# A change to a kernel

A Trainium2 kernel in Tile for eight cores. Each change is traced through the code before it is run; then its result is given, and at the end why.

## The inputs

From the reference program:

~~~python
kernel_name = 'mk_cond_resid_d4_seqx_r2_5446cb'
~~~

The reference program's inputs, by name, type and shape, before any split over the cores:

~~~text
x: bfloat16 [32, 128, 2048]
cond_128: bfloat16 [32, 128]
fside_S_0: bfloat16 [128]
L0_cond_weight: bfloat16 [128, 32, 9]
L0_cond_c_weight: bfloat16 [128, 128]
L1_cond_W0: bfloat16 [128, 128]
L1_cond_b0: bfloat16 [128]
L1_cond_W1: bfloat16 [128, 128]
L1_cond_b1: bfloat16 [128]
L1_cond_W2: bfloat16 [128, 8]
L1_cond_b2: bfloat16 [8]
L1_cond_weight: bfloat16 [8, 128, 128, 1]
L1_cond_bias_k: bfloat16 [8, 128]
L2_cond_W0: bfloat16 [128, 128]
L2_cond_b0: bfloat16 [128]
L2_cond_W1: bfloat16 [128, 128]
L2_cond_b1: bfloat16 [128]
L2_cond_W2: bfloat16 [128, 8]
L2_cond_b2: bfloat16 [8]
L2_cond_weight: bfloat16 [8, 128, 128, 1]
L2_cond_bias_k: bfloat16 [8, 128]
L3_cond_weight: bfloat16 [128, 32, 9]
L3_cond_c_weight: bfloat16 [128, 128]
~~~

## The kernel

This version passes the check below.

~~~python
from concourse import mybir
from concourse.libnrt import PhysicalAddress, logical_to_physical_core_id
import concourse.replica_groups as rg
BF = mybir.dt.bfloat16
F32 = mybir.dt.float32
ACT = mybir.ActivationFunctionType
ALU = mybir.AluOpType
AX = mybir.AxisListType
XA = 104
Z_CUTS = [0, 102, 307, 512]
JOBS = [(0, Z_CUTS[k], Z_CUTS[k + 1]) for k in range(3)] + [(b, lo, hi) for b in (1, 2, 3) for lo, hi in ((0, 255), (255, 512))]
ENG = mybir.EngineType
def input_shard_spec():
    b = ("core_a", "core_b", "hbm")
    return {"x": (b, None, None), "cond_128": (b, None)}
def kernel(tc, ins, outs):
    nc = tc.nc
    out = outs[0]
    NB = 4
    with (
        tc.sbuf_pool(name="const", bufs=1) as cp,
        tc.sbuf_pool(name="work", bufs=2) as wp,
        tc.psum_pool(name="pss", bufs=3) as pss,
        tc.psum_pool(name="psm", bufs=5) as psm,
        nc.allow_non_contiguous_dma(reason="small transposed loads"),
    ):
      with tc.manual_schedule(engines={ENG.PE, ENG.DVE, ENG.Activation, ENG.Pool, ENG.SP}):
        V_, A_ = "V", "A"
        cT = cp.tile([128, NB], BF, name="cT")
        W0 = [cp.tile([128, 128], BF, name=f"W0_{l}") for l in (0, 1)]
        W1 = [cp.tile([128, 128], BF, name=f"W1_{l}") for l in (0, 1)]
        KW = [cp.tile([128, 8, 128], BF, name=f"KW_{l}") for l in (0, 1)]
        br0 = [cp.tile([1, 128], BF, name=f"br0_{l}") for l in (0, 1)]
        br1 = [cp.tile([1, 128], BF, name=f"br1_{l}") for l in (0, 1)]
        bk = [cp.tile([128, 128], BF, name=f"bk_{l}") for l in (0, 1)]
        W2 = cp.tile([128, 2, 8], BF, name="W2")
        br2 = cp.tile([1, 2, 8], BF, name="br2")
        craw = [cp.tile([128, 288], BF, name=f"craw{i}") for i in range(2)]
        cw = [cp.tile([128, 128], BF, name=f"cw{i}") for i in range(2)]
        frow = cp.tile([1, 128], BF, name="frow")
        xs = [cp.tile([128, 2048], BF, name=f"x{b}") for b in range(NB)]
        ident = cp.tile([128, 128], BF, name="ident")
        ones = cp.tile([1, 128], BF, name="ones")
        onesm = cp.tile([128, 128], BF, name="onesm")
        warm = cp.tile([128, 512], BF, name="warm")
        dummy = cp.tile([128, 8], F32, name="dummy")
        wpad = [cp.tile([128, 16, 32], BF, name=f"wpad{i}") for i in range(2)]
        E = cp.tile([128, 2, 4, 16], BF, name="E")
        xp = [cp.tile([128, 4, 514], BF, name=f"xp{i}") for i in range(2)]
        x3 = [cp.tile([128, 4, 514], BF, name=f"x3{i}") for i in range(2)]
        yt = [cp.tile([128, 4, 512], BF, name=f"y{i}") for i in range(2)]
        eyes = cp.tile([128, 32], BF, name="eyes")
        R = cp.tile([128, 16], BF, name="R")
        own = cp.tile([128, 8], F32, name="own")
        irep = cp.tile([128, 4, 128], BF, name="irep")
        TT = [cp.tile([128, 12, 128], BF, name=f"TT{i}") for i in range(2)]
        VB = cp.tile([128, 8], F32, name="VB")
        Z = [cp.tile([128, 2048], BF, name=f"z{b}") for b in range(NB)]
        L = lambda l, n: ins[f"L{l + 1}_cond_{n}"]
        def load(eng, t, s):
            eng.dma_start(out=t, in_=s)
        nc.vector.memset(ident[:], 0.0)
        nc.vector.memset(warm[:], 0.0)
        nc.vector.memset(dummy[:], 0.0)
        nc.scalar.activation(out=dummy[:, 0:4], in_=dummy[:, 4:8], func=ACT.Gelu)
        for l in (0, 1):
            load(nc.gpsimd, br0[l][:], L(l, "b0")[:].unsqueeze(0))
        for l in (0, 1):
            load(nc.gpsimd, br1[l][:], L(l, "b1")[:].unsqueeze(0))
        for l in (0, 1):
            load(nc.gpsimd, br2[:, l, :], L(l, "b2")[:].unsqueeze(0))
        nc.vector.memset(ones[:], 1.0)
        nc.vector.memset(onesm[:], 1.0)
        for i in (0, 1):
            nc.vector.memset(wpad[i][:], 0.0)
            nc.vector.memset(bk[i][:], 0.0)
        nc.gpsimd.affine_select(out=ident[:], in_=ident[:], compare_op=ALU.not_equal, fill=1.0, base=0,
                                pattern=[[-1, 128]], channel_multiplier=1)
        load(nc.gpsimd, frow[:], ins["fside_S_0"][:].unsqueeze(0))
        for l in (0, 1):
            load(nc.gpsimd, bk[l][0:128:16, :], L(l, "bias_k")[:, :])
        load(nc.sync, cT[:], ins["cond_128"][:, :].rearrange("b d -> d b"))
        for l in (0, 1):
            load(nc.sync, W0[l][:], L(l, "W0")[:, :])
        for l in (0, 1):
            load(nc.sync, W1[l][:], L(l, "W1")[:, :])
        for l in (0, 1):
            load(nc.sync, W2[:, l, :], L(l, "W2")[:, :])
        load(nc.sync, craw[0][:], ins["L0_cond_weight"][:, :, :].rearrange("o i t -> o (i t)"))
        load(nc.sync, xs[0][:, 0:4 * XA], ins["x"][0, :, 0:4 * XA])
        for l in (0, 1):
            load(nc.sync, KW[l][:], L(l, "weight")[:, :, :, :].rearrange("k (r j) i one -> (k r) j (i one)", j=8))
        load(nc.sync, cw[0][:], ins["L0_cond_c_weight"][:, :])
        load(nc.sync, craw[1][:], ins["L3_cond_weight"][:, :, :].rearrange("o i t -> o (i t)"))
        load(nc.sync, cw[1][:], ins["L3_cond_c_weight"][:, :])
        load(nc.sync, xs[0][:, 4 * XA:2048], ins["x"][0, :, 4 * XA:2048])
        for b in (1, 2, 3):
            load(nc.sync, xs[b][:], ins["x"][b])
        for t in xp + x3:
            nc.vector.memset(t[:, :, 0:514:513], 0.0)
        with nc.allow_low_precision("exact 0/1 sum"):
            nc.vector.reduce_sum(out=eyes[:], in_=ident[:].rearrange("p (g i) -> p i g", g=4), axis=AX.X)
        def evac(e, o, i, bias=None):
            if e == V_:
                if bias is None:
                    nc.vector.tensor_copy(out=o, in_=i)
                else:
                    nc.vector.tensor_scalar(out=o, in0=i, scalar1=bias, scalar2=None, op0=ALU.add)
            elif bias is None:
                nc.scalar.copy(out=o, in_=i)
            else:
                nc.scalar.activation(out=o, in_=i, func=ACT.Identity, bias=bias)
        def fill_a(i):
            nc.vector.tensor_copy(out=wpad[i][:, 3:12, :], in_=craw[i][:].rearrange("o (i t) -> o t i", t=9))
        def fill_b(i):
            nc.vector.tensor_tensor(out=wpad[i][:, 7, :], in0=wpad[i][:, 7, :], in1=eyes[:], op=ALU.add)
        def toeplitz_mm(i, s4):
            ps = psm.tile([128, 512], F32, name="ps_m")
            for s in range(4):
                si = 4 * s4 + s
                nc.tensor.matmul(ps[:, 128 * s:128 * s + 128], lhsT=wpad[i][:, si:si + 4, :], rhs=ident[:],
                                 start=True, stop=True)
            return ps
        def toeplitz_evac(i, s4, ps, e):
            evac(e, TT[i][:, 4 * s4:4 * s4 + 4, :], ps[:].rearrange("p (a b) -> p a b", a=4))
        cwT = [cp.tile([128, 128], BF, name=f"cwT{i}") for i in (0, 1)]
        def context_mm(i):
            ps = psm.tile([128, 512], F32, name="ps_m")
            nc.tensor.matmul(ps[:, 0:128], lhsT=cw[i][:], rhs=ident[:], start=True, stop=True)
            return ps
        def context_evac(i, ps, e):
            evac(e, cwT[i][:], ps[:, 0:128])
        def context(i):
            context_fin(i, context_acc(i))
        def context_acc(i):
            ps2 = psm.tile([128, 512], F32, name="ps_m")
            nc.tensor.matmul(ps2[:, 0:4], lhsT=cwT[i][:], rhs=cT[:], start=True, stop=False)
            nc.tensor.matmul(ps2[:, 0:4], lhsT=frow[:], rhs=ones[:, 0:4], start=False, stop=True)
            return ps2
        def context_fin(i, ps2):
            nc.vector.tensor_copy(out=VB[:, 4 * i:4 * i + 4], in_=ps2[:, 0:4])
        def groups(n):
            k = 4 if n <= 128 else 2 if n <= 256 else 1
            return [list(range(s, s + k)) for s in range(0, 4, k)]
        def conv(b, i, src, dst, m0, m1, engs, gs):
            n = m1 - m0
            for gi, ql in enumerate(groups(n)):
                if gi not in gs:
                    continue
                ps = psm.tile([128, 512], F32, name="ps_m")
                for s, q in enumerate(ql):
                    for j in (-1, 0, 1):
                        for g in range(4):
                            sl = slice(32 * g, 32 * g + 32)
                            nc.tensor.matmul(ps[sl, s * n:s * n + n], lhsT=TT[i][:, 4 * j - q + 7, sl],
                                             rhs=src[:, g, 1 + m0 + j:1 + m1 + j], start=(j == -1), stop=(j == 1))
                evac(engs[gi % len(engs)], dst[:, ql[0]:ql[-1] + 1, m0:m1],
                     ps[:, 0:len(ql) * n].rearrange("p (q m) -> p q m", m=n), bias=VB[:, 4 * i + b:4 * i + b + 1])
        def stage_0(b, m0, m1, engs, gs=range(4)):
            conv(b, 0, xp[b % 2], yt[b % 2], m0, m1, engs, gs)
        def stage_3(b, m0, m1, engs, gs=range(4)):
            conv(b, 1, x3[b % 2], Z[b][:].rearrange("c (m q) -> c q m", q=4), m0, m1, engs, gs)
        def quads(w, src, a0, a1, gs=range(4)):
            n = a1 - a0
            for gi, gl in enumerate(groups(n)):
                if gi not in gs:
                    continue
                ps = psm.tile([128, 512], F32, name="ps_m")
                for s, g in enumerate(gl):
                    for p in range(4):
                        nc.tensor.matmul(ps[32 * p:32 * p + 32, s * n:s * n + n], lhsT=w[:, 32 * g:32 * g + 32],
                                         rhs=src[:, p, a0:a1], start=True, stop=True)
                yield gl, ps
        def stage_T(b, a0, a1, engs, gs=range(4)):
            n = a1 - a0
            for gi, (gl, ps) in enumerate(quads(ident, xs[b][:].rearrange("c (m p) -> c p m", p=4), a0, a1, gs)):
                evac(engs[gi % len(engs)], xp[b % 2][:, gl[0]:gl[-1] + 1, 1 + a0:1 + a1],
                     ps[:, 0:len(gl) * n].rearrange("p (g m) -> p g m", m=n))
        def stage_M(b, a0, a1, engs):
            n = a1 - a0
            for gi, (gl, ps) in enumerate(quads(MT[:, b, :], yt[b % 2], a0, a1)):
                e = engs[gi % len(engs)]
                if e == V_ and len(gl) > 1:
                    nc.vector.tensor_tensor(
                        out=x3[b % 2][:, gl[0]:gl[-1] + 1, 1 + a0:1 + a1],
                        in0=ps[:, 0:len(gl) * n].rearrange("p (g m) -> p g m", m=n),
                        in1=U[:, b, gl[0]:gl[-1] + 1].unsqueeze(2).to_broadcast([128, len(gl), n]), op=ALU.add)
                else:
                    for s, g in enumerate(gl):
                        evac(e, x3[b % 2][:, g, 1 + a0:1 + a1], ps[:, s * n:s * n + n], bias=U[:, b, g:g + 1])
        N1T = cp.tile([128, 4, 128], BF, name="N1T")
        A2T = cp.tile([128, 4, 128], BF, name="A2T")
        N1 = cp.tile([128, 4, 128], BF, name="N1")
        MT = cp.tile([128, 4, 128], BF, name="MT")
        UN = cp.tile([128, 4], BF, name="UN")
        U = cp.tile([128, 4, 4], F32, name="U")
        PA = [None, None]
        def maps_mix(l):
            PA[l] = pss.tile([128, 512], F32, name="ps_s")
            for j in range(8):
                nc.tensor.matmul(PA[l][:, 64 * j:64 * j + 64], lhsT=KW[l][:, j, :],
                                 rhs=E[:, l].rearrange("p b r -> p (b r)"), start=True, stop=True)
        def mix(l, b):
            return PA[l][:].rearrange("i (j b r) -> i b r j", j=8, b=4)[:, b]
        split = lambda t: t.rearrange("i (r j) -> i r j", j=8)
        def maps_norm_a(b):
            nc.vector.scalar_tensor_tensor(out=split(N1T[:, b, :]), in0=mix(0, b), scalar=rs[:, b:b + 1],
                                           in1=split(ident[:]), op0=ALU.mult, op1=ALU.add)
        def maps_norm_b(b):
            nc.scalar.activation(out=split(A2T[:, b, :]), in_=mix(1, b), func=ACT.Copy, scale=rs[:, 4 + b:5 + b])
        def maps_turn(b0, b1, e):
            pt = psm.tile([128, 512], F32, name="ps_m")
            n = 128 * (b1 - b0)
            for b in range(b0, b1):
                nc.tensor.matmul(pt[:, 128 * (b - b0):128 * (b - b0) + 128], lhsT=N1T[:, b, :], rhs=ident[:],
                                 start=True, stop=True)
            evac(e, N1[:, b0:b1, :].rearrange("p b i -> p (b i)"), pt[:, 0:n])
        def maps_compose(b0, b1):
            pm = pss.tile([128, 512], F32, name="ps_s")
            pu = psm.tile([128, 512], F32, name="ps_m")
            n = 128 * (b1 - b0)
            for b in range(b0, b1):
                c = slice(128 * (b - b0), 128 * (b - b0) + 128)
                nc.tensor.matmul(pm[:, c], lhsT=N1[:, b, :], rhs=A2T[:, b, :], start=True, stop=False)
                nc.tensor.matmul(pm[:, c], lhsT=N1[:, b, :], rhs=ident[:], start=False, stop=True)
            for b in range(b0, b1):
                nc.tensor.matmul(pu[:, b:b + 1], lhsT=A2T[:, b, :], rhs=abb[:, b:b + 1], start=True, stop=False)
                nc.tensor.matmul(pu[:, b:b + 1], lhsT=ident[:], rhs=abb[:, 4 + b:5 + b], start=False, stop=True)
            nc.vector.tensor_copy(out=MT[:, b0:b1, :].rearrange("p b i -> p (b i)"), in_=pm[:, 0:n])
            nc.vector.tensor_copy(out=UN[:, b0:b1], in_=pu[:, b0:b1])
            return pu
        def maps_u(b0, b1, pu):
            for g in range(4):
                nc.tensor.matmul(pu[:, 16 + 4 * g + b0:16 + 4 * g + b1], lhsT=irep[:, g, :], rhs=UN[:, b0:b1],
                                 start=True, stop=True)
            return lambda: nc.vector.tensor_copy(out=U[:, b0:b1, :].rearrange("p b g -> p g b"),
                                                 in_=pu[:, 16:32].rearrange("p (g b) -> p g b", b=4)[:, :, b0:b1])
        wps = psm.tile([128, 512], F32, name="ps_m")
        def filler(*ns):
            for n in ns:
                nc.tensor.matmul(wps[:, 0:n], lhsT=warm[:, 0:128], rhs=warm[:, 0:n], start=True, stop=True)
        filler(512, 512, 512, 512, 512)
        def mlp_layer(W, br, rhs, name, fill_n):
            ps = pss.tile([128, 512], F32, name="ps_s")
            for l in (0, 1):
                r = rhs[:, 0:4] if rhs.shape[1] == 4 else rhs[:, 4 * l:4 * l + 4]
                nc.tensor.matmul(ps[:, 4 * l:4 * l + 4], lhsT=W[l][:], rhs=r, start=True, stop=False)
                if l == 1:
                    filler(*fill_n)
                nc.tensor.matmul(ps[:, 4 * l:4 * l + 4], lhsT=br[l][:], rhs=ones[:, 0:4], start=False, stop=True)
            h = cp.tile([128, 2, 4], BF, name=name)
            nc.scalar.activation(out=h[:].rearrange("p l b -> p (l b)"), in_=ps[:, 0:8], func=ACT.Gelu)
            return h
        h1 = mlp_layer(W0, br0, cT, "h1", ())
        filler(512)
        h2 = mlp_layer(W1, br1, h1[:].rearrange("p l b -> p (l b)"), "h2", ())
        filler(512)
        nc.scalar.activation(out=dummy[:, 0:4], in_=h2[:, 0, :], func=ACT.Exp)
        hw = cp.tile([128, 2, 4, 8], BF, name="hw")
        nc.vector.tensor_tensor(out=hw[:], in0=h2[:].unsqueeze(3).to_broadcast([128, 2, 4, 8]),
                                in1=W2[:].unsqueeze(2).to_broadcast([128, 2, 4, 8]), op=ALU.mult)
        psl = pss.tile([128, 512], F32, name="ps_s")
        pl3 = psl[:, 0:64].rearrange("p (c k) -> p c k", k=8)
        nc.tensor.matmul(psl[:, 0:64], lhsT=onesm[:], rhs=hw[:].rearrange("p l b k -> p (l b k)"), start=True, stop=False)
        filler(256)
        nc.tensor.matmul(psl[:, 0:64], lhsT=ones[:], rhs=br2[:].unsqueeze(2).to_broadcast([1, 2, 4, 8]),
                         start=False, stop=True)
        fill_a(0)
        with nc.allow_low_precision("exact 0/1 sum"):
            nc.vector.reduce_sum(out=R[:], in_=ident[:].rearrange("p (k r) -> p r k", k=8), axis=AX.X)
        fill_b(0)
        mx = cp.tile([128, 8], F32, name="mx")
        lg = cp.tile([128, 8, 8], F32, name="lg")
        ex = cp.tile([128, 8, 8], F32, name="ex")
        exo = cp.tile([128, 8, 8], F32, name="exo")
        eo = cp.tile([128, 8], F32, name="eo")
        eob = cp.tile([128, 8], BF, name="eob")
        sm = cp.tile([128, 8], F32, name="sm")
        rs = cp.tile([128, 8], F32, name="rs")
        abb = cp.tile([128, 8], BF, name="abb")
        nc.vector.reduce_max(out=mx[:], in_=pl3, axis=AX.X)
        nc.vector.tensor_tensor(out=lg[:], in0=pl3, in1=mx[:].unsqueeze(2).to_broadcast([128, 8, 8]), op=ALU.subtract)
        nc.vector.reduce_sum(out=own[:], in_=ident[:].rearrange("p (k r) -> p k r", k=8), axis=AX.X)
        nc.scalar.activation(out=ex[:], in_=lg[:], func=ACT.Exp)
        nc.vector.tensor_tensor(out=exo[:], in0=ex[:], in1=own[:].unsqueeze(1).to_broadcast([128, 8, 8]), op=ALU.mult)
        nc.vector.reduce_sum(out=sm[:], in_=ex[:], axis=AX.X)
        nc.vector.reduce_sum(out=eo[:], in_=exo[:], axis=AX.X)
        nc.vector.reciprocal(out=rs[:], in_=sm[:])
        nc.vector.tensor_tensor(out=E[:].rearrange("p l b r -> p (l b) r"), in0=eo[:].unsqueeze(2).to_broadcast([128, 8, 16]),
                                in1=R[:].unsqueeze(1).to_broadcast([128, 8, 16]), op=ALU.mult)
        nc.gpsimd.tensor_copy(out=eob[:], in_=eo[:])
        nc.gpsimd.tensor_copy(out=irep[:].rearrange("c g (p o) -> c g p o", p=4),
                              in_=ident[:].rearrange("c (g o) -> c g o", g=4).unsqueeze(2).to_broadcast([128, 4, 4, 32]))
        AV, VA = (A_, V_), (V_, A_)
        Y1 = Z_CUTS[2] + 1
        X1 = Y1 + 1
        stage_T(0, 0, XA, (A_,))
        for s4 in range(3):
            toeplitz_evac(0, s4, toeplitz_mm(0, s4), A_)
        maps_mix(0)
        ps_c0 = context_mm(0)
        maps_mix(1)
        context_evac(0, ps_c0, A_)
        maps_norm_a(0)
        maps_norm_b(0)
        psb = psm.tile([128, 512], F32, name="ps_m")
        for l in (0, 1):
            nc.tensor.matmul(psb[:, 4 * l:4 * l + 4], lhsT=bk[l][:], rhs=eob[:, 4 * l:4 * l + 4], start=True, stop=True)
        ps_c1 = context_mm(1)
        context_evac(1, ps_c1, A_)
        fill_a(1)
        fill_b(1)
        abn = cp.tile([128, 8], F32, name="abn")
        nc.vector.tensor_tensor(out=abn[:], in0=psb[:, 0:8], in1=rs[:], op=ALU.mult)
        nc.vector.tensor_copy(out=abb[:, 0:4], in_=abn[:, 0:4])
        nc.vector.tensor_tensor(out=abb[:, 4:8], in0=abn[:, 0:4], in1=abn[:, 4:8], op=ALU.add)
        maps_turn(0, 1, V_)
        context(0)
        stage_0(0, 0, XA - 1, (A_,))
        pu0 = maps_compose(0, 1)
        toeplitz_evac(1, 0, toeplitz_mm(1, 0), V_)
        toeplitz_evac(1, 1, toeplitz_mm(1, 1), A_)
        toeplitz_evac(1, 2, toeplitz_mm(1, 2), A_)
        u0 = maps_u(0, 1, pu0)
        u0()
        stage_M(0, 0, XA - 1, (V_,))
        context(1)
        stage_T(0, XA, X1, VA)
        stage_3(0, 0, XA - 2, (A_,))
        for b in (1, 2, 3):
            maps_norm_a(b)
            maps_norm_b(b)
        stage_0(0, XA - 1, Y1, VA)
        stage_T(0, X1, 512, VA)
        maps_turn(1, 4, A_)
        stage_T(1, 0, 257, VA, gs=(0, 1))
        stage_M(0, XA - 1, Y1, VA)
        stage_0(0, Y1, 512, VA, gs=(0,))
        stage_3(0, Z_CUTS[1], Z_CUTS[2], AV)
        stage_0(0, Y1, 512, VA, gs=(1,))
        stage_T(1, 0, 257, VA, gs=(2, 3))
        pu1 = maps_compose(1, 4)
        stage_M(0, Y1, 512, VA)
        stage_0(1, 0, 256, AV)
        maps_u(1, 4, pu1)()
        stage_3(0, Z_CUTS[2], 512, AV)
        stage_T(1, 257, 512, VA)
        stage_M(1, 0, 256, VA)
        for b in (1, 2, 3):
            stage_0(b, 256, 512, AV)
            if b == 1:
                stage_T(2, 0, 512, AV, gs=(0, 1))
                stage_3(b, 0, 255, AV)
                stage_T(2, 0, 512, AV, gs=(2, 3))
            else:
                if b == 2:
                    stage_T(3, 0, 512, AV, gs=(2, 3))
                stage_3(b, 0, 255, AV)
            stage_M(b, 256, 512, VA)
            if b < 3:
                stage_0(b + 1, 0, 256, AV)
            if b == 1:
                stage_T(3, 0, 512, AV, gs=(0, 1))
            stage_3(b, 255, 512, AV)
            if b < 3:
                stage_M(b + 1, 0, 256, VA)
        jobs = []
        for b, m0, m1 in JOBS:
            jobs.append((b, 4 * m0, 4 * m1))
        nj = len(jobs)
        GR = ((1,), (2, 3), (4, 5), (6, 7))
        recv = [[cp.tile([128, len(g), c1 - c0], BF, name=f"r{gi}_{j}") for j, (b, c0, c1) in enumerate(jobs)]
                for gi, g in enumerate(GR)]
        slot = lambda r, j: recv[r // 2][j][:, r - GR[r // 2][0], :]
        outr = out.rearrange("(r b) c n -> b c r n", b=NB)
        with tc.collective(replica_groups=[list(range(8))], shared_outs=[t[:] for l in recv for t in l],
                           sems=7 * nj) as cc:
            for arm in tc.SwitchCoreId([mybir.EngineType.Pool, mybir.EngineType.SP], n=128):
                r = arm.logical % 8
                tphys = logical_to_physical_core_id(arm.logical - r)
                pa = PhysicalAddress.from_phys(tphys)
                if r == 0:
                    cc.wait_entry_barrier(synchronizes=[recv[0][0][:]])
                    def store_own(j):
                        b, c0, c1 = jobs[j]
                        nc.sync.dma_start(out=out[b, :, c0:c1], in_=Z[b][:, c0:c1])
                    def store_group(gi, j):
                        b, c0, c1 = jobs[j]
                        g = GR[gi]
                        for q in g:
                            cc.wait_inc(cc.sems[(q - 1) * nj + j], 16 if q < 4 else 8, acquire=[slot(q, j)])
                        nc.sync.dma_start(out=outr[b, :, g[0]:g[-1] + 1, c0:c1], in_=recv[gi][j][:])
                    store_own(0)
                    for j in range(nj):
                        store_group(0, j)
                        store_group(1, j)
                        if j + 1 < nj:
                            store_own(j + 1)
                        store_group(2, j)
                        store_group(3, j)
                else:
                    mask = rg.get_dma_mask_from_physical(arm.pa.phys, tphys)
                    for j, (b, c0, c1) in enumerate(jobs):
                        cc.remote_dma(slot(r, j), Z[b][:, c0:c1], remote_sem=cc.sems[(r - 1) * nj + j],
                                      pid=pa.pnc, routing_id=pa.rid, dma_engine_mask=mask)
~~~

## The check

Each version is built for the chip and then run in the instruction-level simulator with its race detector on. The run must end, and the outputs must be finite and agree with the reference within bounds. A version can fail by a data race, a semaphore race, a deadlock, NaN or inf, wrong values, a read of memory that it has not written, or a refusal by the build. The simulator fills memory that was never written with NaN and refuses most reads of bytes that still belong to an earlier tile. Tile gives a tile its slot at its first write; tiles of one tag take their slots in the order in which the code first writes them, while other ready work may be reordered; a deadlock over slots is found when the kernel is built. The race detector takes semaphore waits and drains, with what follows from them, as order. Queue order serves between TensorE's matmuls and transposes, except in the row-tile case below; on another engine it does not order a compute instruction's write after an earlier compute instruction's read, whatever the distance. It also counts as data races, when nothing orders them, two engines on one PSUM bank and 32-partition quadrant, reads included; two matmuls from different row tiles of one tiling mode into one bank and quadrant; and two Pool instructions in which different Q7 cores both read or both write the same 16 partitions, the cores being counted from each operand's start partition. A wait on an engine's compute instruction covers its earlier compute instructions. Most reads of SBUF or PSUM bytes last written under another tensor's name are refused, padding included.

## Change 1, to the kernel above

~~~diff
--- before.py
+++ after.py
@@ -51,7 +51,6 @@
         yt = [cp.tile([128, 4, 512], BF, name=f"y{i}") for i in range(2)]
         eyes = cp.tile([128, 32], BF, name="eyes")
         R = cp.tile([128, 16], BF, name="R")
-        own = cp.tile([128, 8], F32, name="own")
         irep = cp.tile([128, 4, 128], BF, name="irep")
         TT = [cp.tile([128, 12, 128], BF, name=f"TT{i}") for i in range(2)]
         VB = cp.tile([128, 8], F32, name="VB")
@@ -62,24 +61,24 @@
         nc.vector.memset(ident[:], 0.0)
         nc.vector.memset(warm[:], 0.0)
         nc.vector.memset(dummy[:], 0.0)
+        nc.gpsimd.affine_select(out=ident[:], in_=ident[:], compare_op=ALU.not_equal, fill=1.0, base=0,
+                                pattern=[[-1, 128]], channel_multiplier=1)
+        load(nc.scalar, cT[:], ins["cond_128"][:, :].rearrange("b d -> d b"))
+        for l in (0, 1):
+            load(nc.scalar, br0[l][:], L(l, "b0")[:].unsqueeze(0))
+        load(nc.scalar, br2[:, 1, :], L(1, "b2")[:].unsqueeze(0))
         nc.scalar.activation(out=dummy[:, 0:4], in_=dummy[:, 4:8], func=ACT.Gelu)
         for l in (0, 1):
-            load(nc.gpsimd, br0[l][:], L(l, "b0")[:].unsqueeze(0))
-        for l in (0, 1):
             load(nc.gpsimd, br1[l][:], L(l, "b1")[:].unsqueeze(0))
-        for l in (0, 1):
-            load(nc.gpsimd, br2[:, l, :], L(l, "b2")[:].unsqueeze(0))
+        load(nc.gpsimd, br2[:, 0, :], L(0, "b2")[:].unsqueeze(0))
         nc.vector.memset(ones[:], 1.0)
         nc.vector.memset(onesm[:], 1.0)
         for i in (0, 1):
             nc.vector.memset(wpad[i][:], 0.0)
             nc.vector.memset(bk[i][:], 0.0)
-        nc.gpsimd.affine_select(out=ident[:], in_=ident[:], compare_op=ALU.not_equal, fill=1.0, base=0,
-                                pattern=[[-1, 128]], channel_multiplier=1)
+        for l in (0, 1):
+            load(nc.gpsimd, bk[l][0:128:16, :], L(l, "bias_k")[:, :])
         load(nc.gpsimd, frow[:], ins["fside_S_0"][:].unsqueeze(0))
-        for l in (0, 1):
-            load(nc.gpsimd, bk[l][0:128:16, :], L(l, "bias_k")[:, :])
-        load(nc.sync, cT[:], ins["cond_128"][:, :].rearrange("b d -> d b"))
         for l in (0, 1):
             load(nc.sync, W0[l][:], L(l, "W0")[:, :])
         for l in (0, 1):
@@ -87,12 +86,13 @@
         for l in (0, 1):
             load(nc.sync, W2[:, l, :], L(l, "W2")[:, :])
         load(nc.sync, craw[0][:], ins["L0_cond_weight"][:, :, :].rearrange("o i t -> o (i t)"))
+        kw = lambda l: load(nc.sync, KW[l][:], L(l, "weight")[:, :, :, :].rearrange("k (r j) i one -> (k r) j (i one)", j=8))
+        kw(0)
         load(nc.sync, xs[0][:, 0:4 * XA], ins["x"][0, :, 0:4 * XA])
-        for l in (0, 1):
-            load(nc.sync, KW[l][:], L(l, "weight")[:, :, :, :].rearrange("k (r j) i one -> (k r) j (i one)", j=8))
+        kw(1)
         load(nc.sync, cw[0][:], ins["L0_cond_c_weight"][:, :])
+        load(nc.sync, cw[1][:], ins["L3_cond_c_weight"][:, :])
         load(nc.sync, craw[1][:], ins["L3_cond_weight"][:, :, :].rearrange("o i t -> o (i t)"))
-        load(nc.sync, cw[1][:], ins["L3_cond_c_weight"][:, :])
         load(nc.sync, xs[0][:, 4 * XA:2048], ins["x"][0, :, 4 * XA:2048])
         for b in (1, 2, 3):
             load(nc.sync, xs[b][:], ins["x"][b])
@@ -100,6 +100,7 @@
             nc.vector.memset(t[:, :, 0:514:513], 0.0)
         with nc.allow_low_precision("exact 0/1 sum"):
             nc.vector.reduce_sum(out=eyes[:], in_=ident[:].rearrange("p (g i) -> p i g", g=4), axis=AX.X)
+            nc.vector.reduce_sum(out=R[:], in_=ident[:].rearrange("p (k r) -> p r k", k=8), axis=AX.X)
         def evac(e, o, i, bias=None):
             if e == V_:
                 if bias is None:
@@ -110,41 +111,35 @@
                 nc.scalar.copy(out=o, in_=i)
             else:
                 nc.scalar.activation(out=o, in_=i, func=ACT.Identity, bias=bias)
-        def fill_a(i):
-            nc.vector.tensor_copy(out=wpad[i][:, 3:12, :], in_=craw[i][:].rearrange("o (i t) -> o t i", t=9))
-        def fill_b(i):
-            nc.vector.tensor_tensor(out=wpad[i][:, 7, :], in0=wpad[i][:, 7, :], in1=eyes[:], op=ALU.add)
-        def toeplitz_mm(i, s4):
+        def fill(i, eng):
+            eng.tensor_copy(out=wpad[i][:, 3:12, :], in_=craw[i][:].rearrange("o (i t) -> o t i", t=9))
+            eng.tensor_tensor(out=wpad[i][:, 7, :], in0=wpad[i][:, 7, :], in1=eyes[:], op=ALU.add)
+        def toeplitz(i, q, e):
             ps = psm.tile([128, 512], F32, name="ps_m")
-            for s in range(4):
-                si = 4 * s4 + s
-                nc.tensor.matmul(ps[:, 128 * s:128 * s + 128], lhsT=wpad[i][:, si:si + 4, :], rhs=ident[:],
+            for k in range(3):
+                si = 3 - q + 4 * k
+                nc.tensor.matmul(ps[:, 128 * k:128 * k + 128], lhsT=wpad[i][:, si:si + 4, :], rhs=ident[:],
                                  start=True, stop=True)
-            return ps
-        def toeplitz_evac(i, s4, ps, e):
-            evac(e, TT[i][:, 4 * s4:4 * s4 + 4, :], ps[:].rearrange("p (a b) -> p a b", a=4))
-        cwT = [cp.tile([128, 128], BF, name=f"cwT{i}") for i in (0, 1)]
-        def context_mm(i):
+            evac(e, TT[i][:, 3 - q:12 - q:4, :], ps[:, 0:384].rearrange("p (a b) -> p a b", a=3))
+        cwT = cp.tile([128, 2, 128], BF, name="cwT")
+        def context_turn(e):
             ps = psm.tile([128, 512], F32, name="ps_m")
-            nc.tensor.matmul(ps[:, 0:128], lhsT=cw[i][:], rhs=ident[:], start=True, stop=True)
-            return ps
-        def context_evac(i, ps, e):
-            evac(e, cwT[i][:], ps[:, 0:128])
-        def context(i):
-            context_fin(i, context_acc(i))
-        def context_acc(i):
-            ps2 = psm.tile([128, 512], F32, name="ps_m")
-            nc.tensor.matmul(ps2[:, 0:4], lhsT=cwT[i][:], rhs=cT[:], start=True, stop=False)
-            nc.tensor.matmul(ps2[:, 0:4], lhsT=frow[:], rhs=ones[:, 0:4], start=False, stop=True)
-            return ps2
-        def context_fin(i, ps2):
-            nc.vector.tensor_copy(out=VB[:, 4 * i:4 * i + 4], in_=ps2[:, 0:4])
-        def groups(n):
-            k = 4 if n <= 128 else 2 if n <= 256 else 1
-            return [list(range(s, s + k)) for s in range(0, 4, k)]
+            for i in (0, 1):
+                nc.tensor.matmul(ps[:, 128 * i:128 * i + 128], lhsT=cw[i][:], rhs=ident[:], start=True, stop=True)
+            evac(e, cwT[:].rearrange("d i o -> d (i o)"), ps[:, 0:256])
+        def context_acc():
+            ps = psm.tile([128, 512], F32, name="ps_m")
+            for i in (0, 1):
+                nc.tensor.matmul(ps[:, 4 * i:4 * i + 4], lhsT=cwT[:, i, :], rhs=cT[:], start=True, stop=False)
+                nc.tensor.matmul(ps[:, 4 * i:4 * i + 4], lhsT=frow[:], rhs=ones[:, 0:4], start=False, stop=True)
+            nc.vector.tensor_copy(out=VB[:], in_=ps[:, 0:8])
+        def groups(n, sizes=None):
+            if sizes is None:
+                sizes = (4,) if n <= 128 else (2, 2) if n <= 256 else (1, 1, 1, 1)
+            return [list(range(sum(sizes[:i]), sum(sizes[:i + 1]))) for i in range(len(sizes))]
         def conv(b, i, src, dst, m0, m1, engs, gs):
             n = m1 - m0
-            for gi, ql in enumerate(groups(n)):
+            for gi, ql in enumerate(groups(n, (2, 1, 1) if 128 < n <= 256 else None)):
                 if gi not in gs:
                     continue
                 ps = psm.tile([128, 512], F32, name="ps_m")
@@ -160,9 +155,9 @@
             conv(b, 0, xp[b % 2], yt[b % 2], m0, m1, engs, gs)
         def stage_3(b, m0, m1, engs, gs=range(4)):
             conv(b, 1, x3[b % 2], Z[b][:].rearrange("c (m q) -> c q m", q=4), m0, m1, engs, gs)
-        def quads(w, src, a0, a1, gs=range(4)):
+        def quads(w, src, a0, a1, gs=range(4), sizes=None):
             n = a1 - a0
-            for gi, gl in enumerate(groups(n)):
+            for gi, gl in enumerate(groups(n, sizes)):
                 if gi not in gs:
                     continue
                 ps = psm.tile([128, 512], F32, name="ps_m")
@@ -178,7 +173,7 @@
                      ps[:, 0:len(gl) * n].rearrange("p (g m) -> p g m", m=n))
         def stage_M(b, a0, a1, engs):
             n = a1 - a0
-            for gi, (gl, ps) in enumerate(quads(MT[:, b, :], yt[b % 2], a0, a1)):
+            for gi, (gl, ps) in enumerate(quads(MT[:, b, :], yt[b % 2], a0, a1, sizes=(1, 1, 1, 1) if n > 128 else None)):
                 e = engs[gi % len(engs)]
                 if e == V_ and len(gl) > 1:
                     nc.vector.tensor_tensor(
@@ -239,120 +234,118 @@
         def filler(*ns):
             for n in ns:
                 nc.tensor.matmul(wps[:, 0:n], lhsT=warm[:, 0:128], rhs=warm[:, 0:n], start=True, stop=True)
-        filler(512, 512, 512, 512, 512)
+        filler(512, 512, 512, 256)
         def mlp_layer(W, br, rhs, name, fill_n):
             ps = pss.tile([128, 512], F32, name="ps_s")
             for l in (0, 1):
                 r = rhs[:, 0:4] if rhs.shape[1] == 4 else rhs[:, 4 * l:4 * l + 4]
                 nc.tensor.matmul(ps[:, 4 * l:4 * l + 4], lhsT=W[l][:], rhs=r, start=True, stop=False)
-                if l == 1:
+                if l == 0:
                     filler(*fill_n)
                 nc.tensor.matmul(ps[:, 4 * l:4 * l + 4], lhsT=br[l][:], rhs=ones[:, 0:4], start=False, stop=True)
             h = cp.tile([128, 2, 4], BF, name=name)
             nc.scalar.activation(out=h[:].rearrange("p l b -> p (l b)"), in_=ps[:, 0:8], func=ACT.Gelu)
             return h
-        h1 = mlp_layer(W0, br0, cT, "h1", ())
-        filler(512)
-        h2 = mlp_layer(W1, br1, h1[:].rearrange("p l b -> p (l b)"), "h2", ())
-        filler(512)
+        h1 = mlp_layer(W0, br0, cT, "h1", (256,))
+        filler(384)
+        h2 = mlp_layer(W1, br1, h1[:].rearrange("p l b -> p (l b)"), "h2", (256,))
+        filler(384)
         nc.scalar.activation(out=dummy[:, 0:4], in_=h2[:, 0, :], func=ACT.Exp)
         hw = cp.tile([128, 2, 4, 8], BF, name="hw")
         nc.vector.tensor_tensor(out=hw[:], in0=h2[:].unsqueeze(3).to_broadcast([128, 2, 4, 8]),
                                 in1=W2[:].unsqueeze(2).to_broadcast([128, 2, 4, 8]), op=ALU.mult)
         psl = pss.tile([128, 512], F32, name="ps_s")
-        pl3 = psl[:, 0:64].rearrange("p (c k) -> p c k", k=8)
-        nc.tensor.matmul(psl[:, 0:64], lhsT=onesm[:], rhs=hw[:].rearrange("p l b k -> p (l b k)"), start=True, stop=False)
-        filler(256)
-        nc.tensor.matmul(psl[:, 0:64], lhsT=ones[:], rhs=br2[:].unsqueeze(2).to_broadcast([1, 2, 4, 8]),
+        lv = psl[:, 0:72].rearrange("p (c k) -> p c k", k=9)
+        for l in (0, 1):
+            o = lv[:, 4 * l:4 * l + 4, 8]
+            nc.tensor.matmul(o, lhsT=W2[:, l, :].unsqueeze(2).to_broadcast([128, 8, 16]), rhs=h2[:, l, :], start=True, stop=False)
+            nc.tensor.matmul(o, lhsT=br2[:, l, :].unsqueeze(2).to_broadcast([1, 8, 16]), rhs=ones[:, 0:4], start=False, stop=True)
+        nc.tensor.matmul(lv[:, :, 0:8], lhsT=onesm[:], rhs=hw[:].rearrange("p l b k -> p (l b k)"), start=True, stop=False)
+        nc.tensor.matmul(lv[:, :, 0:8], lhsT=ones[:], rhs=br2[:].unsqueeze(2).to_broadcast([1, 2, 4, 8]),
                          start=False, stop=True)
-        fill_a(0)
-        with nc.allow_low_precision("exact 0/1 sum"):
-            nc.vector.reduce_sum(out=R[:], in_=ident[:].rearrange("p (k r) -> p r k", k=8), axis=AX.X)
-        fill_b(0)
+        filler(512, 256)
         mx = cp.tile([128, 8], F32, name="mx")
-        lg = cp.tile([128, 8, 8], F32, name="lg")
-        ex = cp.tile([128, 8, 8], F32, name="ex")
-        exo = cp.tile([128, 8, 8], F32, name="exo")
-        eo = cp.tile([128, 8], F32, name="eo")
+        lg = cp.tile([128, 8, 9], F32, name="lg")
+        ex = cp.tile([128, 8, 9], F32, name="ex")
         eob = cp.tile([128, 8], BF, name="eob")
         sm = cp.tile([128, 8], F32, name="sm")
         rs = cp.tile([128, 8], F32, name="rs")
         abb = cp.tile([128, 8], BF, name="abb")
-        nc.vector.reduce_max(out=mx[:], in_=pl3, axis=AX.X)
-        nc.vector.tensor_tensor(out=lg[:], in0=pl3, in1=mx[:].unsqueeze(2).to_broadcast([128, 8, 8]), op=ALU.subtract)
-        nc.vector.reduce_sum(out=own[:], in_=ident[:].rearrange("p (k r) -> p k r", k=8), axis=AX.X)
+        nc.vector.reduce_max(out=mx[:], in_=lv[:, :, 0:8], axis=AX.X)
+        nc.vector.tensor_tensor(out=lg[:], in0=lv, in1=mx[:].unsqueeze(2).to_broadcast([128, 8, 9]), op=ALU.subtract)
         nc.scalar.activation(out=ex[:], in_=lg[:], func=ACT.Exp)
-        nc.vector.tensor_tensor(out=exo[:], in0=ex[:], in1=own[:].unsqueeze(1).to_broadcast([128, 8, 8]), op=ALU.mult)
-        nc.vector.reduce_sum(out=sm[:], in_=ex[:], axis=AX.X)
-        nc.vector.reduce_sum(out=eo[:], in_=exo[:], axis=AX.X)
-        nc.vector.reciprocal(out=rs[:], in_=sm[:])
-        nc.vector.tensor_tensor(out=E[:].rearrange("p l b r -> p (l b) r"), in0=eo[:].unsqueeze(2).to_broadcast([128, 8, 16]),
+        fill(0, nc.vector)
+        nc.vector.tensor_tensor(out=E[:].rearrange("p l b r -> p (l b) r"), in0=ex[:, :, 8:9].to_broadcast([128, 8, 16]),
                                 in1=R[:].unsqueeze(1).to_broadcast([128, 8, 16]), op=ALU.mult)
-        nc.gpsimd.tensor_copy(out=eob[:], in_=eo[:])
+        nc.gpsimd.tensor_copy(out=eob[:], in_=ex[:, :, 8])
         nc.gpsimd.tensor_copy(out=irep[:].rearrange("c g (p o) -> c g p o", p=4),
                               in_=ident[:].rearrange("c (g o) -> c g o", g=4).unsqueeze(2).to_broadcast([128, 4, 4, 32]))
+        fill(1, nc.gpsimd)
+        nc.vector.reduce_sum(out=sm[:], in_=ex[:, :, 0:8], axis=AX.X)
+        nc.vector.reciprocal(out=rs[:], in_=sm[:])
         AV, VA = (A_, V_), (V_, A_)
         Y1 = Z_CUTS[2] + 1
         X1 = Y1 + 1
+        toeplitz(0, 0, A_)
+        maps_mix(0)
         stage_T(0, 0, XA, (A_,))
-        for s4 in range(3):
-            toeplitz_evac(0, s4, toeplitz_mm(0, s4), A_)
-        maps_mix(0)
-        ps_c0 = context_mm(0)
+        toeplitz(0, 1, V_)
+        toeplitz(0, 2, A_)
+        maps_norm_a(0)
         maps_mix(1)
-        context_evac(0, ps_c0, A_)
-        maps_norm_a(0)
+        context_turn(A_)
+        toeplitz(0, 3, A_)
+        psb = psm.tile([128, 512], F32, name="ps_m")
+        for l in (0, 1):
+            nc.tensor.matmul(psb[:, 4 * l:4 * l + 4], lhsT=bk[l][:], rhs=eob[:, 4 * l:4 * l + 4], start=True, stop=True)
+        maps_turn(0, 1, V_)
         maps_norm_b(0)
-        psb = psm.tile([128, 512], F32, name="ps_m")
-        for l in (0, 1):
-            nc.tensor.matmul(psb[:, 4 * l:4 * l + 4], lhsT=bk[l][:], rhs=eob[:, 4 * l:4 * l + 4], start=True, stop=True)
-        ps_c1 = context_mm(1)
-        context_evac(1, ps_c1, A_)
-        fill_a(1)
-        fill_b(1)
+        context_acc()
         abn = cp.tile([128, 8], F32, name="abn")
         nc.vector.tensor_tensor(out=abn[:], in0=psb[:, 0:8], in1=rs[:], op=ALU.mult)
         nc.vector.tensor_copy(out=abb[:, 0:4], in_=abn[:, 0:4])
         nc.vector.tensor_tensor(out=abb[:, 4:8], in0=abn[:, 0:4], in1=abn[:, 4:8], op=ALU.add)
-        maps_turn(0, 1, V_)
-        context(0)
         stage_0(0, 0, XA - 1, (A_,))
+        toeplitz(1, 0, V_)
         pu0 = maps_compose(0, 1)
-        toeplitz_evac(1, 0, toeplitz_mm(1, 0), V_)
-        toeplitz_evac(1, 1, toeplitz_mm(1, 1), A_)
-        toeplitz_evac(1, 2, toeplitz_mm(1, 2), A_)
+        toeplitz(1, 1, A_)
         u0 = maps_u(0, 1, pu0)
         u0()
         stage_M(0, 0, XA - 1, (V_,))
-        context(1)
+        toeplitz(1, 2, A_)
+        toeplitz(1, 3, A_)
         stage_T(0, XA, X1, VA)
         stage_3(0, 0, XA - 2, (A_,))
-        for b in (1, 2, 3):
-            maps_norm_a(b)
-            maps_norm_b(b)
+        maps_norm_a(1)
+        maps_norm_b(1)
         stage_0(0, XA - 1, Y1, VA)
         stage_T(0, X1, 512, VA)
-        maps_turn(1, 4, A_)
+        maps_turn(1, 2, A_)
         stage_T(1, 0, 257, VA, gs=(0, 1))
         stage_M(0, XA - 1, Y1, VA)
         stage_0(0, Y1, 512, VA, gs=(0,))
         stage_3(0, Z_CUTS[1], Z_CUTS[2], AV)
-        stage_0(0, Y1, 512, VA, gs=(1,))
+        stage_0(0, Y1, 512, VA, gs=(1, 2))
         stage_T(1, 0, 257, VA, gs=(2, 3))
-        pu1 = maps_compose(1, 4)
+        pu1 = maps_compose(1, 2)
         stage_M(0, Y1, 512, VA)
-        stage_0(1, 0, 256, AV)
-        maps_u(1, 4, pu1)()
+        stage_0(1, 0, 256, AV, gs=(0,))
+        maps_u(1, 2, pu1)()
         stage_3(0, Z_CUTS[2], 512, AV)
+        stage_0(1, 0, 256, AV, gs=(1, 2))
         stage_T(1, 257, 512, VA)
         stage_M(1, 0, 256, VA)
         for b in (1, 2, 3):
-            stage_0(b, 256, 512, AV)
             if b == 1:
-                stage_T(2, 0, 512, AV, gs=(0, 1))
+                stage_0(b, 256, 512, AV, gs=(0,))
                 stage_3(b, 0, 255, AV)
-                stage_T(2, 0, 512, AV, gs=(2, 3))
+                stage_0(b, 256, 512, AV, gs=(1, 2))
+                stage_T(2, 0, 512, AV)
+                for k in (2, 3):
+                    maps_norm_a(k)
+                    maps_norm_b(k)
             else:
+                stage_0(b, 256, 512, AV)
                 if b == 2:
                     stage_T(3, 0, 512, AV, gs=(2, 3))
                 stage_3(b, 0, 255, AV)
@@ -360,8 +353,12 @@
             if b < 3:
                 stage_0(b + 1, 0, 256, AV)
             if b == 1:
+                maps_turn(2, 4, A_)
+            stage_3(b, 255, 512, AV)
+            if b == 1:
+                pu1 = maps_compose(2, 4)
                 stage_T(3, 0, 512, AV, gs=(0, 1))
-            stage_3(b, 255, 512, AV)
+                maps_u(2, 4, pu1)()
             if b < 3:
                 stage_M(b + 1, 0, 256, VA)
         jobs = []
~~~

### Trace

1. Hunks, in order.
- `own` goes.
- `affine_select` on `ident` moves up. `cT`, `br0` and `br2[:, 1]` load on the scalar queue; `br2[:, 0]`, `bk` and `frow` stay on gpsimd.
- The sync loads of `KW` and `cw[1]` are reordered. `R` is computed next to `eyes`.
- `fill(i, eng)` replaces `fill_a`/`fill_b`. `toeplitz(i, q, e)` makes three matmuls per q. `cwT` is one tile, with `context_turn` and `context_acc`.
- `groups` takes sizes: conv (2,1,1), `stage_M` (1,1,1,1).
- Filler widths change. `psl` gets 72 columns viewed as [128,8,9], with column 8 the partition's own logit; `exo` and `eo` go.
- The schedule is reordered. Norm/turn/compose runs for batches (0), (1), (2,3), so `PA` (tag `ps_s`) and `pu1` (tag `ps_m`) live differently.

2. Loads and constants. `ident` is memset before `affine_select`, and both precede the reductions to `eyes` and `R`. `R` sits in the `allow_low_precision` block. `bk[i]` is memset in the loop above its load. The halves of `br2` are separate regions, both loaded before the logit matmuls. `cT` on the Activation queue is a plain, non-casting DMA, which the Trainium skill's DMA page allows on that queue. `own` has no reader left: its only use was `exo`.

3. Is the own-logit column the same quantity? The old `own[p,k]` was 1 where p//16 == k, and `eo` picked exp of logit p//16. Now `lhsT=W2[:, l, :].unsqueeze(2).to_broadcast([128, 8, 16])` has column m = 16k + r holding W2[:, l, k]. Output partition m therefore receives the logit of k = m//16, with rhs `h2[:, l, :]` giving four batch columns. The bias operand is [1,8,16], K = 1, against `ones[:, 0:4]`. Output `lv[:, 4*l:4*l+4, 8]` is columns 8, 17, 26, 35 for l=0 and 44, 53, 62, 71 for l=1. Own logits skip the bf16 rounding of `hw`, a difference of rounding size against the sum in `sm`. The value agrees.

4. Do the accumulation groups in `psl` clobber one another? A `start=True` matmul clears written-bits over the whole bank on each 32-partition quadrant its output touches, as the Trainium skill's PSUM page states. Here each group starts and stops before the next starts: l=0, then l=1, then the 64-column group. Clearing leaves data intact, and no later matmul adds to columns 8, 17 and so on. All 72 columns are written before `lg` reads `lv`. The strided output has 64 elements for 64 in rhs, and TensorE alone touches the bank until `reduce_max`.

5. Downstream of `ex`. `E` takes `ex[:, :, 8:9]` broadcast to [128,8,16] and `R` broadcast to the same shape. `eob` is a gpsimd copy from SBUF, legal. `sm` sums 0:8 only, then `rs`; both stand in the code before `maps_norm_a(0)`.

6. `fill(1, nc.gpsimd)`. The copy writes `wpad[1][:, 3:12, :]`, then the add reads and writes `wpad[1][:, 7, :]`. All operands are SBUF and start at partition 0, so each Q7 core meets only its own 16 partitions. The read-after-write is between two accesses of one tile, for which Tile emits the wait. The memset on vector and the `craw[1]` DMA are tracked the same way.

7. `toeplitz` indices. q=0: si = 3, 7, 11, the last slice 11:15 of 16. q=3: 0, 4, 8. The destination `3 - q:12 - q:4` is 3,7,11 for q=0; 2,6,10 for q=1; 0,4,8 for q=3: three entries for the 384 columns. `conv` reads `4 * j - q + 7`, the same three. All four q of `TT[0]` precede `stage_0(0, 0, XA - 1, ...)`, and all four of `TT[1]` precede `stage_3(0, 0, XA - 2, ...)`. `VB` is whole after `context_acc()`, before the first conv.

8. Are any groups skipped? Conv with n=204, 205, 255 or 256 has three groups. `stage_0(0, Y1, 512)` runs (0,) then (1, 2); `stage_0(1, 0, 256)` and `stage_0(1, 256, 512)` likewise; other calls use `range(4)`. n=257 has four groups. The widest bank use is 2·256 = 512 columns. `stage_M` with n over 128 makes four single tiles, each evacuated with `bias=U[:, b, g:g+1]`; n=103 keeps the four-wide vector form. Covered.

9. Read-before-write in the new order. `stage_0(1, 0, 256, gs=(0,))` reads `xp[1]` up to column 257, which `stage_T(1, 0, 257)` wrote for all g. `stage_M(1, 0, 256)` follows all of `stage_0(1, 0, 256)` and `maps_u(1, 2, pu1)()`. `stage_3(1, 0, 255)` reads `x3[1]` to column 256, the last one written by that `stage_M`. For b=2, `maps_norm_a(2)`, `maps_turn(2, 4)`, `maps_compose(2, 4)` and `maps_u(2, 4)` all stand before `stage_M(2, 0, 256)`. `stage_T(2)` overwrites `xp[0]` after the last `stage_0(0)`; `stage_T(3, gs=(0, 1))` overwrites `xp[1]` after `stage_0(1, 256, 512)`. Tracked dependencies follow this code order.

10. Do the `ps_s` slots deadlock (3 banks)? Order: h1, h2, `psl`, PA0, PA1, pm(0,1), pm(1,2), pm(2,4). PA0 and PA1 now live until `maps_norm_a(3)`/`maps_norm_b(3)`, after pm(1,2) is first written. If slots rotated strictly, pm(1,2) would need PA0's slot, whose readers come later, and the build would find a cycle. Tile allocates from a free pool at first write: pm(0,1) is dead after its `MT` copy, earlier in the code, so its bank is free. At most PA0, PA1 and one pm are live: three.

11. The same question for `ps_m` (5 banks). `pu1` of `maps_compose(1, 2)` is held across four tiles of `stage_M(0, Y1, 512)` and one of `stage_0(1, 0, 256, gs=(0,))`, then `maps_u`. That fifth tile would also collide under rotation. From the free pool it takes a bank of an evacuated `stage_M` tile. `psb` is held over two tiles, `pu0` over one, and the last `pu1` over two of `stage_T(3)`. `wps` ends with `filler(512, 256)`, ahead of the `toeplitz` calls.

12. Bank sharing between engines. `PA[0]` is read only by vector and `PA[1]` only by scalar, in separate banks. In `pu`, `maps_u` writes after the `UN` copy because `rhs=UN[:, b0:b1]` depends on it. `context_acc` and `context_turn` finish their matmuls before one engine reads.

13. Weighing. No missing writer, wrong index or open hazard was found. The riskiest new access is the first write of pm in `maps_compose(1, 2)` while both `PA` tiles live; the earlier `MT` copy, the last reader of pm(0,1), closes it given free-pool allocation. The zero-step stationary operand is the lesser doubt: the Trainium skill gives no rule against it and allows column steps from -1,023 to 1,024 even for fast weight load. The forecast is that the version passes, with a slot deadlock as the main alternative.

Verdict before the run: it passes the check (chance of passing: 80 in 100).

### Result

The version was refused by the build.

~~~text
AssertionError: matmul: the stationary operand (lhsT) lowers to [[16, 128], [1, 8], [0, 16]], which must be a [K, M] pattern with exactly one free dimension (got 3 dims including the partition dim); slice or rearrange lhsT so its free dims merge (the compiler back end: "RHS AP can only have one free dimension")
~~~

## Trying a fix

The message refuses a matmul whose stationary operand lowers to [[16, 128], [1, 8], [0, 16]]. These numbers are those of `W2[:, l, :].unsqueeze(2).to_broadcast([128, 8, 16])`: `W2` has rows of 2*8 = 16 elements over 128 partitions, then eight logits at step 1, then each repeated 16 times at step 0. Steps 1 and 0 cannot merge, so two free dimensions remain where one is allowed. The change set this off by adding the own-logit matmuls. Its bias matmul makes the same slip with `br2[:, l, :]` broadcast to [1, 8, 16]. The repair here supplies the 128 columns m = 16k + r as stored elements with step 1. Expanded copies do that, and keep the partition order that `R` and `E` expect; swapping the broadcast dimensions would not merge either.

~~~diff
--- before.py
+++ after.py
@@ -252,4 +252,8 @@
         filler(384)
         nc.scalar.activation(out=dummy[:, 0:4], in_=h2[:, 0, :], func=ACT.Exp)
+        W2x = cp.tile([128, 2, 8, 16], BF, name="W2x")
+        br2x = cp.tile([1, 2, 8, 16], BF, name="br2x")
+        nc.vector.tensor_copy(out=W2x[:], in_=W2[:].unsqueeze(3).to_broadcast([128, 2, 8, 16]))
+        nc.vector.tensor_copy(out=br2x[:], in_=br2[:].unsqueeze(3).to_broadcast([1, 2, 8, 16]))
         hw = cp.tile([128, 2, 4, 8], BF, name="hw")
         nc.vector.tensor_tensor(out=hw[:], in0=h2[:].unsqueeze(3).to_broadcast([128, 2, 4, 8]),
@@ -259,6 +263,6 @@
         for l in (0, 1):
             o = lv[:, 4 * l:4 * l + 4, 8]
-            nc.tensor.matmul(o, lhsT=W2[:, l, :].unsqueeze(2).to_broadcast([128, 8, 16]), rhs=h2[:, l, :], start=True, stop=False)
-            nc.tensor.matmul(o, lhsT=br2[:, l, :].unsqueeze(2).to_broadcast([1, 8, 16]), rhs=ones[:, 0:4], start=False, stop=True)
+            nc.tensor.matmul(o, lhsT=W2x[:, l, :, :], rhs=h2[:, l, :], start=True, stop=False)
+            nc.tensor.matmul(o, lhsT=br2x[:, l, :, :], rhs=ones[:, 0:4], start=False, stop=True)
         nc.tensor.matmul(lv[:, :, 0:8], lhsT=onesm[:], rhs=hw[:].rearrange("p l b k -> p (l b k)"), start=True, stop=False)
         nc.tensor.matmul(lv[:, :, 0:8], lhsT=ones[:], rhs=br2[:].unsqueeze(2).to_broadcast([1, 2, 4, 8]),
~~~

Each slice `W2x[:, l, :, :]` and `br2x[:, l, :, :]` is 8*16 contiguous elements, so its free dimensions merge into 128, as those of `wpad[i][:, si:si + 4, :]` do. The bf16 copies are exact and Tile orders them after the loads and before the matmuls. The two tiles take 1 KiB per partition. What remains is a fault that the refusal hid, above all over the `ps_s` or `ps_m` slots; passing is still the likelier result. Chance of passing: 80 in 100.

The patched version passed the check.

The pass confirms that expanded tiles are accepted as stationary operands, and that the refusal hid no second fault the check finds; the patched version was not run on a chip. It cures the fault and keeps the own-logit column. It gives up the copy-free operands: two vector copies now stand before `hw`, although `hw` needs neither. Placing them behind `hw` is another option, which no run tested.

## Why change 1 failed

The deciding rule comes from the build's message: outside `perf_mode=DoubleRow`, a stationary operand has to lower to one free dimension, so all its columns must lie at one step. Before the change, the logit matmuls had plain tiles as `lhsT`, `onesm[:]` and `ones[:]`; the broadcast of `br2` stood only as `rhs`, where the passing version still has it. The exponential of the partition's own logit was picked on the vector engine with `own`.

On a chip. The build refuses this version, so no program exists and nothing reaches a chip.

The trace in hindsight. Step 3 indexed the operand's columns as 16k + r and checked their values, but did not ask whether such an access pattern is a legal stationary operand. Step 13 raised the doubt and closed it on the absence of a rule, adding a range of column steps. That range presumes a single column step; this operand has two, 1 and 0. The printed code held a hint: every `lhsT` in the passing kernel reduces to one free dimension, `wpad[i][:, si:si + 4, :]` included, since its four rows of 32 are contiguous and merge to 128. Multi-dimensional broadcasts appeared only as `rhs` or as operands of vector and gpsimd instructions.

The slot arguments of steps 10 and 11 agree with the pass of the patched version, which leaves the order of the PSUM tiles untouched.

To carry over. When a change gives a matmul a broadcast or multi-dimensional `lhsT`, write out its [step, count] list and check that the free dimensions merge into one. A form already accepted as `rhs` does not show that it is accepted as `lhsT`.
